# A change to a kernel

A Trainium2 kernel in raw Bass. Each change is traced through the code before it is run; then its result is given, and at the end why.

## The inputs

From the reference program:

~~~python
kernel_name = 'mk_vit_tower_d2_tok_img512_r4_c2bea9'
~~~

The reference program's inputs, by name, type and shape:

~~~text
x: float32 [32, 3, 96, 96]
L0_tok_W_main: float32 [64, 768]
L0_tok_b_main: float32 [64]
L0_tok_W_sx: float32 [16, 768]
L0_tok_b_sx: float32 [16]
L0_tok_W_sy: float32 [16, 768]
L0_tok_b_sy: float32 [16]
L0_tok_ln_g: float32 [128]
L0_tok_ln_b: float32 [128]
L0_attn_Wq: float32 [128, 128]
L0_attn_Wk: float32 [128, 128]
L0_attn_Wv: float32 [128, 128]
L0_attn_Wo: float32 [128, 128]
L0_attn_W1: float32 [512, 128]
L0_attn_b1: float32 [512]
L0_attn_W2: float32 [128, 512]
L0_attn_b2: float32 [128]
L0_attn_g1: float32 [128]
L0_attn_be1: float32 [128]
L0_attn_g2: float32 [128]
L0_attn_be2: float32 [128]
L0_ffn_W1: float32 [128, 128]
L0_ffn_b1: float32 [128]
L0_ffn_W2: float32 [128, 128]
L0_ffn_b2: float32 [128]
L1_attn_K1_w: float32 [128, 128]
L1_attn_K1_b: float32 [128]
L1_attn_Q1_w: float32 [128, 128]
L1_attn_K2_w: float32 [128, 128]
L1_attn_K2_b: float32 [128]
L1_attn_Q2_w: float32 [128, 128]
L1_attn_V_w: float32 [128, 128]
L1_attn_lambda_q1: float32 [8, 1]
L1_attn_lambda_k1: float32 [8, 1]
L1_attn_lambda_q2: float32 [8, 1]
L1_attn_lambda_k2: float32 [8, 1]
L1_attn_gn_w: float32 [128]
L1_attn_gn_b: float32 [128]
L1_attn_out_w: float32 [128, 128]
L1_attn_out_b: float32 [128]
L1_ffn_ln1_g: float32 [128]
L1_ffn_ln1_b: float32 [128]
L1_ffn_wq: float32 [128, 128]
L1_ffn_wk: float32 [128, 128]
L1_ffn_wv: float32 [128, 128]
L1_ffn_wo: float32 [128, 128]
L1_ffn_ln2_g: float32 [128]
L1_ffn_ln2_b: float32 [128]
L1_ffn_wr: float32 [128, 64]
L1_ffn_w1: float32 [64, 128, 512]
L1_ffn_b1: float32 [64, 512]
L1_ffn_w2: float32 [64, 512, 128]
L1_ffn_b2: float32 [64, 128]
~~~

## The kernel

This version passes the check below. Parts that the changes do not touch are left out, as marked.

~~~python
from contextlib import ExitStack
import numpy as np
import concourse.bass as bass
from concourse import mybir
ALU = mybir.AluOpType
ACT = mybir.ActivationFunctionType
F32 = mybir.dt.float32
BF16 = mybir.dt.bfloat16
U32 = mybir.dt.uint32
AX_X = mybir.AxisListType.X
D = 128
H = 8
HD = D // H
QUADS = 4
IMG = 32
CH, PX, GRID = 3, 16, 6
SEQ = GRID * GRID
T = IMG * SEQ
NB = 4
IB = IMG // NB
TB = T // NB
TP = 96
TPB = TB // TP
NT = T // TP
PAIRS = IB // 2
HALF = 64
SROWS = HALF + SEQ
F0 = 512
FC = F0 // D
E, FF = 64, 512
# ... lines 31 to 39 stand in the diff
NOWHERE = 1.0e6
GSIZE = D // 4 * SEQ
# ... lines 42 to 48 stand in the diff
BLOCKS = {}
_at = 0
for _name, _n in (("tok", 6), ("L0_attn_Wq", 1), ("L0_attn_Wq_rot", 1), ("L0_attn_Wk", 1), ("L0_attn_Wk_rot", 1),
                  ("L0_attn_Wv", 1), ("L0_attn_Wo", 1), ("L0_attn_W1", FC), ("L0_attn_W2", FC),
# ... lines 53 to 64 left out
def constants():
    c = np.zeros((D, CONST_COLS), np.float32)
    def put(name, value):
        a, n = CONST[name]
        value = np.asarray(value, np.float32)
        c[:value.shape[0], a:a + n] = value
# ... lines 71 to 81 left out
    put("parity", np.stack([(f // HD) % 2 == 0, (f // HD) % 2 == 1], 1))
    half = HD // 2
    inv = (np.float32(1.0) / np.float32(10000.0) ** (np.arange(0, HD, 2, dtype=np.float32) / np.float32(HD)))
    angle = (np.arange(SEQ, dtype=np.float32)[:, None] * inv.astype(np.float32)[None, :]).astype(np.float32)
    d = f % HD
# ... lines 87 to 99 stand in the diff
    put = {"const": constants()}
    x = ins["x"].reshape(NB, IB, CH, GRID, PX, GRID, PX).transpose(2, 4, 6, 0, 1, 3, 5)
    put["patches"] = x.reshape(6, D, NB, TB).transpose(1, 2, 0, 3)
    hp = PX // 2
# ... lines 104 to 119 left out
    bias = np.stack([np.stack([ins["L0_tok_b_sx" if q < 2 else "L0_tok_b_sy"], ins["L0_tok_b_main"][PX * q:PX * q + PX]])
# ... lines 121 to 130 left out
ORDER_FOUND = """
# ... lines 132 to 148 left out
    dif_sums2:2 gn_sum:1 moe_turn:0 dif_mix:2 gn_center:1 dif_v:3 gn_var:1 gn_rstd:1 gn_apply:1 dif_scores:3
    dif_out:1 moe_norm_a:1 dif_flip:2 moe_norm_b:1 dif_scores2:3 dif_pv:2 moe_qk:0 dif_sums:3 moe_turn:1 gn_sum:2
    dif_sums2:3 gn_center:2 moe_qk:1 dif_mix:3 moe_v:0 dif_flip:3 gn_var:2 gn_rstd:2 gn_apply:2 moe_scores:0
    dif_pv:3 dif_out:2 moe_v:1 gn_sum:3 moe_norm_a:2 moe_sums:0 gn_center:3 moe_norm_b:2 moe_scores:1 dif_base:3
# ... lines 153 to 162 stand in the diff
JOBS = {"tok_z": 1, "tok_shift": 1, "tok_turn": 1,
        "src_turn": 1, "rope_qk": 4, "rope_v": 2, "rope_flip": PAIRS, "rope_pv": 1, "rope_out": 1,
# ... lines 165 to 199 stand in the diff
    out_count_stages = ("rope_out", "net_out", "mix_out", "dif_out", "moe_out")
    def counts(names):
        found = {}
        for stage, b in ORDER:
# ... lines 204 to 206 left out
    normed_count = {(s.split("_")[0], b): n for (s, b), n in counts([p + "_norm_b" for p in normed_parts]).items()}
# ... lines 208 to 215 left out
    with ctx:
        def sb(name, shape, dt=F32):
            return ctx.enter_context(nc.sbuf_tensor(name, shape, dt))
        def sem(name):
            return ctx.enter_context(nc.semaphore(name))
        SC = PAIRS * 2 * SEQ
        scores = ctx.enter_context(nc.psum_tensor("scores", [D, QUADS, 512], F32))
        banks = [ctx.enter_context(nc.psum_tensor(f"bank{i}", [D, 512], F32)) for i in range(4)]
        bank_full = [sem(f"bank{i}_full") for i in range(4)]
        ring = sb("ring", [D, RING, 1024])
        cst = sb("cst", [D, CONST_COLS])
        def const(name, rows=D):
            a, n = CONST[name]
            return cst[0:rows, a:a + n]
        work = sb("work", [D, WORK])
        class Share:
            def __init__(self):
                self.at = 0
            def take(self, shape, dt=F32):
                n = int(np.prod(shape))
                a = work[:, self.at:self.at + n]
                self.at += n
                assert self.at <= WORK, self.at
                names = "abcdef"[:len(shape)]
                return a.rearrange(f"p ({' '.join(names)}) -> p {' '.join(names)}", **dict(zip(names, shape)))
# ... lines 241 to 249 left out
        second.at = max(second.at, first.at)
        qT = second.take([2, 2, TB])
        kT = second.take([2, TB])
        rot_a = second.take([2, TB])
        rot_b = second.take([2, TB])
# ... lines 255 to 265 stand in the diff
        rows = sb("rows", [TP, len(ROWS), D])
        cols = sb("cols", [D, NCOLS])
        tok_bias = cols[:, NCOLS - 1:NCOLS]
        net_bias = cols[:, len(COLS):len(COLS) + FC]
# ... lines 270 to 273 left out
        b1T = sb("b1T", [D, FC, E])
        b2nat = sb("b2nat", [E, D])
        h = sb("h", [TP, NT, D])
        src = sb("src", [TP, NT, D])
        mid = sb("mid", [TP, NT, D])
        norm = sb("norm", [TP, NT, D])
# ... lines 280 to 294 left out
        gate = sb("gate", [TP, NT, 4])
        oh = sb("oh", [TP, NT, 2, E])
        oh_both = sb("oh_both", [TP, NT, E], BF16)
        run = sb("run", [TP, NB + 1, E], BF16)
        before16 = sb("before16", [TP, TP], BF16)
        ones16 = sb("ones16", [TP, TP], BF16)
        cum = sb("cum", [TP, TPB, 2, E])
# ... lines 302 to 335 stand in the diff
        def fill(pe, job):
            n = job_number[job]
            if n >= 4:
                name, count = taken(jobs[n - 4])
                pe.wait_ge(S[name], count)
            return banks[n % 4]
        def filled(job):
            return bank_full[job_number[job] % 4]
        def read(eng, job):
            n = job_number[job]
            eng.wait_ge(bank_full[n % 4], n // 4 + 1)
            return banks[n % 4]
        def taken(job):
            stage, b, i = job
            part = stage.split("_")[0]
            at = {"rope": 0, "dif": 1, "moe": 2}.get(part, 0) * NB + b
            if stage.endswith("_turn") and part in turned_parts:
                return "x_turned", turned_count[part, b]
            if stage in ("rope_v", "dif_v", "moe_v"):
                return "v_ready", 4 * at + 2 * i + 2
            if stage in ("rope_flip", "dif_flip", "moe_flip"):
                return "pT_ready", PAIRS * at + i + 1
            if stage in ("rope_pv", "dif_pv", "moe_pv"):
                return "ctx_ready", at + 1
            if stage in out_count_stages:
                return "out_added", out_count[stage, b]
            return {
                "tok_z": ("z_biased", b + 1), "tok_shift": ("tok_added", b + 1), "tok_turn": ("tok_back", b + 1),
                "rope_qk": ("rot_parts", 4 * b + i + 1),
                "net_in": ("hid_ready", FC * b + i + 1), "mix_in": ("hid_ready", FC * NB + b + 1),
                "dif_qk": ("k_ready", 2 * NB + 4 * b + i + 1) if i % 2 else ("q_ready", NB + 2 * b + i // 2 + 1),
# ... lines 367 to 375 stand in the diff
                self.eng, self.s, self.n = eng, s, 0
            def step(self, ins):
                ins.then_inc(self.s, 1)
                self.n += 1
            def link(self, ins):
                self.step(ins)
                self.eng.wait_ge(self.s, self.n)
            def settle(self):
                self.eng.wait_ge(self.s, self.n)
        def block_of(name, i=0):
            return wT[:, BLOCKS[name][0] + i, :]
        def row(name):
            return rows[:, ROWS.index(name), :].unsqueeze(1).broadcast_to([TP, TPB, D])
# ... lines 389 to 391 left out
        def tiles(t, b):
            return t[:, TPB * b:TPB * b + TPB, :]
# ... lines 394 to 401 left out
        def _(sp):
            sp.dma_start(cst[:, :], ins["const"]).then_inc(S["const_in"], 16)
            sp.dma_start(wT[:, 0:6, :], ins["weights"][:, 0:6, :]).then_inc(S["patch_weights_in"], 16)
            sp.dma_start(cols[:, :], ins["cols"]).then_inc(S["patch_weights_in"], 16)
            for b in range(NB):
                sp.dma_start(patchT[:, b, :, :], ins["patches"][:, b, :, :]).then_inc(x_in[b], 16)
                if b == 1:
                    sp.dma_start(rows[:, :, :], ins["rows"].partition_broadcast(TP).rearrange("p (n c) -> p n c", c=D)).then_inc(S["rows_in"], 16)
                if b == 2:
                    sp.dma_start(wT[:, 6:NBLOCKS, :], ins["weights"][:, 6:NBLOCKS, :]).then_inc(S["weights_in"], 16)
            sp.dma_start(lambdas[:, :, :], ins["lambdas"].partition_broadcast(SROWS).rearrange("p (n h) -> p n h", h=H)
                         ).then_inc(S["lambdas_in"], 16)
# ... lines 414 to 427 stand in the diff
            for b in range(NB):
                sp.wait_ge(S["final_ready"], b + 1)
                sp.dma_start(out.rearrange("i s c -> (i s) c").rearrange("(n p) c -> p n c", p=TP)[:, TPB * b:TPB * b + TPB, :],
                             tiles(res, b)).then_inc(S["stored"], 16)
            sp.wait_ge(S["stored"], 16 * NB)
        @block.gpsimd
# ... lines 434 to 439 stand in the diff
            pool.memset(vd[:, :, :, :], 0.0).then_inc(S["v_pads"], 1)
            pool.wait_ge(S["const_in"], 16)
            pool.tensor_copy(before16[:, :], const("before", TP)).then_inc(S["before_made"], 1)
            pool.wait_ge(S["before_made"], 1)
# ... lines 444 to 448 left out
            def rsqrt(b, twice=False):
# ... lines 450 to 460 left out
                if not twice:
                    pool.tensor_tensor(n, n, r, ALU.mult).then_inc(S["rstd_ready"], 1)
# ... lines 463 to 469 left out
            for stage, b in ORDER:
# ... lines 471 to 486 left out
                if stage == "tok_norm_a" and b == NB - 1:
                    pool.wait_ge(S["z_biased"], NB)
                    pool.memset(probs[:, :, :, :, :, SEQ:HALF], 0.0).then_inc(S["probs_pads"], 1)
                if stage == "tok_norm_b":
                    pool.wait_ge(S["normed"], normed_count["tok", b])
# ... lines 492 to 494 left out
                    pool.tensor_tensor(tiles(h, b), tiles(h, b), row("L0_tok_ln_b"), ALU.add).then_inc(S["h_norm"], 1)
                if stage == "x2_norm_b":
                    pool.wait_ge(S["normed"], normed_count["x2", b])
                    st.link(pool.tensor_tensor(tiles(norm, b), tiles(norm, b), row("L0_attn_g2"), ALU.mult))
                    pool.tensor_tensor(tiles(norm, b), tiles(norm, b), row("L0_attn_be2"), ALU.add).then_inc(S["x2_ready"], 1)
                if stage in ("mix_base", "dif_base"):
                    pool.wait_ge(S["var"], var_of[name + "_norm_a", b])
                    pool.tensor_tensor(tiles(mid, b), tiles(h, b), row("L0_ffn_b2" if stage[0] == "m" else "L1_attn_out_b"), ALU.add
                                       ).then_inc(S["base_ready"], 1)
                if stage == "rt_gate":
                    pool.wait_ge(S["picked"], b + 1)
                    pool.wait_ge(S["run_ready"], b + 1)
                    g = TPB * b
                    st.link(pool.tensor_tensor(run[:, b + 1, :], run[:, b, :], oh_both[:, g, :], ALU.add))
                    for i in range(1, TPB):
                        last = pool.tensor_tensor(run[:, b + 1, :], run[:, b + 1, :], oh_both[:, g + i, :], ALU.add)
                        if i < TPB - 1:
# ... lines 512 to 526 stand in the diff
                if stage == "rt_store":
                    pool.wait_ge(S["out_added"], out_count["moe_out", b])
                    pool.tensor_tensor(tiles(h, b), tiles(h, b), tiles(src, b), ALU.add).then_inc(S["h_summed"], 1)
                if stage == "rope_qk":
                    pool.wait_ge(S["rot_parts"], 4 * b + 2)
                    pool.tensor_tensor(qT[:, b % 2, 0, :], rot_a[:, 0, :], rot_b[:, 0, :], ALU.add).then_inc(S["q_ready"], 1)
                    pool.wait_ge(S["rot_parts"], 4 * b + 4)
                    pool.tensor_tensor(kT[:, b % 2, :], rot_a[:, 1, :], rot_b[:, 1, :], ALU.add).then_inc(S["k_full"], 1)
                if stage in ("rope_sums", "moe_sums", "dif_sums", "dif_sums2"):
# ... lines 536 to 538 left out
                    if stage[:3] != "dif" and flips >= 2:
                        pool.wait_ge(S["pT_ready"], PAIRS * (flips - 1))
# ... lines 541 to 556 left out
                if stage == "x1_affine":
                    if b == 0:
                        pool.wait_ge(S["zero_in"], 32)
                    pool.wait_ge(S["normed"], normed_count["x1", b])
# ... lines 561 to 591 stand in the diff
                return nc.tensor.matmul(o, a, b, start=start, stop=stop)
            def turn(stage, b):
                job = (stage, b, 0)
                o = fill(pe, job)
                source = src if stage == "src_turn" else norm
                pe.wait_ge(S["normed"], normed_count[stage.split("_")[0], b])
                for i in range(TPB):
                    last = nc.tensor.transpose(o[:, TP * i:TP * i + TP], source[:, TPB * b + i, :], const("ident")[0:TP, 0:TP])
                last.then_inc(filled(job), 1)
            def features(job, w, b, n=None):
                o = fill(pe, job)
                x = x_of(job[0], b) if job[0] in ("net_in", "mix_in") else xTp[:, b % 2, 0:IB, 0:SEQ]
                mm(o[:, 0:TB], w, x).then_inc(filled(job), 1)
            def tokens(job, lhs, rhs_list, width=D):
# ... lines 606 to 609 left out
                last.then_inc(filled(job), 1)
            def values(stage, b, w):
                for half in range(2):
                    job = (stage, b, half)
                    o = fill(pe, job)
                    for i in range(IB // 2):
                        at = IB // 2 * half + i
# ... lines 617 to 658 left out
            for stage, b in ORDER:
# ... lines 660 to 751 left out
                elif stage == "moe_scores":
                    pe.wait_ge(S["q_ready"], 3 * NB + b + 1)
                    pe.wait_ge(S["k_ready"], 6 * NB + 2 * (b + 1))
                    score(score_n, b, 0)
                    score_n += 1
                elif stage == "rt_logits":
# ... lines 758 to 760 left out
                    pe.wait_ge(S["x_turned"], turned_count["rt", b])
                    tokens((stage, b, 0), lambda k, i: x_of(stage, b)[:, TP * i:TP * i + TP], [wr[:, :]], width=E)
                elif stage == "rt_count":
                    pe.wait_ge(S["picked"], b + 1)
                    pe.wait_ge(S["run_ready"], b + 1)
                    job = (stage, b, 0)
                    o = fill(pe, job)
                    for i in range(TPB):
                        to = o[0:TP, E * i:E * i + E]
                        mm(to, before16[:, :], oh_both[:, TPB * b + i, :], start=True, stop=False)
                        for j in range(i):
# ... lines 772 to 819 stand in the diff
                return nc.scalar.activation(o, i, f, **kw)
            flip_n = 0
            soft_n = 0
            v_n = 0
            for stage, b in ORDER:
                name = stage.split("_")[0]
                tok = slice(TB * b, TB * b + TB)
                if stage == "rope_v" and b == NB - 1:
                    act.wait_ge(S["lam_ready"], 1)
                    go(lambdas[:, 0:2, :], lambdas[:, 0:2, :], ACT.Exp).then_inc(S["lam_ready"], 1)
                if stage == "tok_z":
# ... lines 831 to 834 left out
                    go(zraw[:, tok], o[:, 0:TB]).then_inc(S["z_raw"], 1)
                    go(tokT[:, tok], o[:, 0:TB], ACT.Identity, bias=tok_bias[:, 0:1]).then_inc(S["z_biased"], 1)
                elif stage == "tok_turn":
                    o = read(act, (stage, b, 0))
                    go(tiles(h, b), o[0:TP, 0:TPB * D].rearrange("p (n c) -> p n c", c=D)).then_inc(S["tok_back"], 1)
# ... lines 840 to 873 left out
                elif stage in ("rope_v", "dif_v", "moe_v"):
                    if v_n == 0:
                        act.wait_ge(S["v_pads"], 1)
                    for half in range(2):
# ... lines 878 to 880 left out
                        for a in range(2):
# ... lines 882 to 885 left out
                            ins_ = go(v5[:, i0 + a:i0 + a + n], o5[:, 0:n])
                            if a and half:
                                ins_ = go(v5[:, 0], o5[:, n])
                            ins_.then_inc(S["v_ready"], 1)
                            v_n += 1
                elif stage in ("dif_qk", "moe_qk"):
                    if stage == "dif_qk" and b == 0:
                        act.wait_ge(S["mask_ready"], 4)
                    for j in range(JOBS[stage]):
# ... lines 895 to 897 left out
                        if j % 2 == 0:
                            ins_ = go(qT[:, b % 2, s, :], o[:, 0:TB])
                            ins_.then_inc(S["q_ready"], 1)
                        else:
                            for a in range(2):
                                if stage == "dif_qk":
                                    ins_ = go(kM[:, b % 2, s, a, :], o[:, 0:TB], ACT.Identity, scale=const("parity")[:, a:a + 1],
                                              bias=masked_bias[:, s, a:a + 1])
                                else:
                                    ins_ = go(kM[:, b % 2, s, a, :], o[:, 0:TB], ACT.Identity, scale=const("parity")[:, a:a + 1])
# ... lines 908 to 913 left out
                elif stage in ("rope_flip", "dif_flip", "moe_flip"):
                    for p in range(PAIRS):
# ... lines 916 to 918 left out
                        go(pT[:, flip_n % 2, :, p, :, :], both).then_inc(S["pT_ready"], 1)
                    flip_n += 1
                elif stage in ("rope_pv", "dif_pv", "moe_pv"):
                    o = read(act, (stage, b, 0))
                    go(ctxT[:, tok], o[:, 0:TB]).then_inc(S["ctx_ready"], 1)
                elif stage == "gn_center":
                    act.wait_ge(S["gn_centred"], b + 1)
                    go(gn_q[:, b % 2, :], ctxT[:, tok], ACT.Square).then_inc(S["square_ready"], 1)
                elif stage == "gn_apply":
                    act.wait_ge(S["gn_scaled"], b + 1)
                    go(ctxT[:, tok], ctxT[:, tok], ACT.Identity, bias=col("L1_attn_gn_b")).then_inc(S["square_ready"], 1)
                elif stage == "net_in":
                    for m in range(0, FC):
                        job = (stage, b, m)
                        o = read(act, job)
                        go(hid[:, m, b % 2, :], o[:, 0:TB], ACT.Relu, bias=net_bias[:, m:m + 1]).then_inc(S["hid_ready"], 1)
                elif stage == "mix_in":
                    job = (stage, b, 0)
                    o = read(act, job)
                    go(hid[:, 0, b % 2, :], o[:, 0:TB], ACT.Gelu, bias=col("L0_ffn_b1")).then_inc(S["hid_ready"], 1)
                elif stage == "rt_logits":
                    o = read(act, (stage, b, 0))
                    go(tiles(lg, b), o[0:TP, 0:TPB * E].rearrange("p (n e) -> p n e", e=E)).then_inc(S["logits_back"], 1)
                elif stage == "rt_gate":
# ... lines 943 to 962 stand in the diff
            st = Steps(dve, S["dve_step"])
            v.memset(scores[:, :, :], 0.0).then_inc(S["scores_zero"], 1)
            moments_n = 0
# ... lines 966 to 982 left out
            for stage, b in ORDER:
# ... lines 984 to 990 left out
                    v.tensor_tensor(lambdas[:, 1, :], lambdas[:, 2, :], lambdas[:, 3, :], ALU.mult).then_inc(S["lam_ready"], 1)
# ... lines 992 to 1097 left out
                    v.tensor_scalar(gn_s[:, 1, im], o[:, 0:IB], 1.0 / GSIZE, None, ALU.mult).then_inc(S["gn_mean_back"], 1)
# ... lines 1099 to 1105 left out
                elif stage == "gn_rstd":
                    o = read(dve, ("gn_var", b, 0))
                    v.tensor_scalar(gn_s[:, 3, im], o[:, 0:IB], 1.0 / GSIZE, None, ALU.mult).then_inc(S["gn_back"], 1)
# ... lines 1109 to 1113 left out
                elif stage == "rt_logits":
# ... lines 1115 to 1118 left out
                    v.tensor_tensor(gate[:, t, 3], top[:, t, 1], top[:, t, 0], ALU.subtract).then_inc(S["logits_ready"], 1)
# ... lines 1120 to 1123 left out
                    st.link(v.tensor_tensor(oh[:, t, :, :], const("iota_e", TP).unsqueeze(1).unsqueeze(1).broadcast_to([TP, TPB, 2, E]),
                                            top_f[:, t, :].unsqueeze(3).broadcast_to([TP, TPB, 2, E]), ALU.is_equal))
                    v.tensor_tensor(oh_both[:, t, :], oh[:, t, 0, :], oh[:, t, 1, :], ALU.add).then_inc(S["picked"], 1)
                elif stage == "rt_gate":
                    dve.wait_ge(S["gate_exp"], b + 1)
                    st.link(v.tensor_scalar(gate[:, t, 3], gate[:, t, 2], 1.0, None, ALU.add))
# ... lines 1130 to 1135 stand in the diff
                    st.link(v.tensor_tensor(cum[:, :, :, :], cnt, oh[:, t, :, :], ALU.mult))
                    v.tensor_reduce(pos[:, t, :], cum[:, :, :, :], AX_X, ALU.add).then_inc(S["placed"], 1)
                    dve.wait_ge(S["placed"], b + 1)
# ... lines 1139 to 1192 stand in the diff
                v.tensor_tensor(res[:, t, :], res[:, t, :], y[:, :, D:2 * D], ALU.add).then_inc(S["final_ready"], 1)
def kernel(**inputs):
    import numpy as _np
# ... lines 1196 to 1208 left out
~~~

## The check

Each version is built for the chip and then run in the instruction-level simulator with its race detector on. The run must end, and the outputs must be finite and agree with the reference within bounds. A version can fail by a data race, a semaphore race, a deadlock, NaN or inf, wrong values, a read of memory that it has not written, or a refusal by the build. The simulator fills memory that was never written with NaN and refuses most reads of bytes that still belong to an earlier tile.

## Change 1, to the kernel above

~~~diff
--- before.py
+++ after.py
@@ -31,9 +31,12 @@
 CAP = 2 * (T * 2 // E)
 SLOTS = E * CAP
 ST = SLOTS // D
-WIN = 96
+XW = D + 2
 RING = 11
-NG = 6
+CHUNKS = (2, 6, 8, 8, 8, 8, 8, 8, 8)
+NX = 4
+NY = 8
+LAG = 2
 WORK = 17088
 EPS = 1e-5
 BEYOND = 8192.0
@@ -42,7 +45,7 @@
 CONST = {}
 _at = 0
 for _name, _n in (("ident", D), ("swap", D), ("order", D), ("group", D), ("parity", 2), ("cos", SEQ), ("sin", SEQ),
-                  ("iota_e", E), ("iota_lo", D), ("iota_hi", ST), ("before", TP), ("ids", 2 * NT)):
+                  ("iota_e", E), ("before", TP), ("ids", 2 * NT)):
     CONST[_name] = (_at, _n)
     _at += _n
 CONST_COLS = _at
@@ -87,13 +90,11 @@
     put("cos", np.cos(angle)[:, d % half].T)
     put("sin", (np.sin(angle)[:, d % half] * np.where(d < half, -1.0, 1.0)).T)
     put("iota_e", np.tile(np.arange(E), (D, 1)))
-    put("iota_lo", np.tile(np.arange(D), (D, 1)))
-    put("iota_hi", np.tile(np.arange(ST), (D, 1)))
     t = np.arange(TP)
     put("before", t[:, None] < t[None, :])
     ids = np.zeros((TP, NT, 2))
     for k in range(2):
-        ids[:, :, k] = 2 * (np.arange(NT)[None, :] * TP + t[:, None]) + k + 1
+        ids[:, :, k] = 2 * (np.arange(NT)[None, :] * TP + t[:, None]) + k
     put("ids", ids.reshape(TP, -1))
     return c
 def packed(ins):
@@ -153,10 +154,10 @@
     moe_flip:0 gn_var:3 gn_rstd:3 moe_sums:1 moe_pv:0 gn_apply:3 moe_out:0 moe_turn:2 rt_norm_a:0 rt_norm_b:0
     dif_out:3 moe_norm_a:3 moe_flip:1 moe_qk:2 rt_turn:0 moe_pv:1 rt_store:0 moe_norm_b:3 moe_v:2 moe_out:1
     moe_turn:3 rt_norm_a:1 rt_logits:0 rt_gate:0 moe_qk:3 rt_norm_b:1 rt_store:1 moe_scores:2 rt_count:0 rt_gm:0
-    rt_turn:1 moe_v:3 moe_sums:2 moe_scores:3 rt_map:0 moe_flip:2 moe_sums:3 rt_logits:1 rt_gate:1 moe_pv:2
+    rt_turn:1 moe_v:3 moe_sums:2 moe_scores:3 moe_flip:2 moe_sums:3 rt_logits:1 rt_gate:1 moe_pv:2
     moe_out:2 moe_flip:3 rt_norm_a:2 rt_count:1 rt_norm_b:2 moe_pv:3 moe_out:3 rt_gm:1 rt_norm_a:3 rt_turn:2
-    rt_logits:2 rt_store:2 rt_map:1 rt_gate:2 rt_count:2 rt_norm_b:3 rt_turn:3 rt_gm:2 rt_logits:3 rt_gate:3
-    rt_map:2 rt_count:3 rt_gm:3 rt_map:3 rt_store:3
+    rt_logits:2 rt_store:2 rt_gate:2 rt_count:2 rt_norm_b:3 rt_turn:3 rt_gm:2 rt_logits:3 rt_gate:3
+    rt_count:3 rt_gm:3 rt_store:3
 """
 def plan():
     return [tuple((w.split(":")[0], int(w.split(":")[1]))) for w in ORDER_FOUND.split()]
@@ -165,35 +166,17 @@
         "x1_turn": 1, "net_in": FC, "net_out": 1, "mix_turn": 1, "mix_in": 1, "mix_out": 1,
         "dif_turn": 1, "dif_qk": 4, "dif_v": 2, "dif_flip": PAIRS, "dif_pv": 1, "gn_sum": 1, "gn_var": 1, "dif_out": 1,
         "moe_turn": 1, "moe_qk": 2, "moe_v": 2, "moe_flip": PAIRS, "moe_pv": 1, "moe_out": 1,
-        "rt_turn": 1, "rt_logits": 1, "rt_count": 1, "rt_map": 1}
+        "rt_turn": 1, "rt_logits": 1, "rt_count": 1}
 def build(nc, ins, out):
     ORDER = plan()
     job_number = {}
     for stage, b in ORDER:
         for i in range(JOBS.get(stage, 0)):
             job_number[stage, b, i] = len(job_number)
-    moe_order = []
-    turned = 0
-    returned = 0
-    for b in range(NB + 1):
-        moe_order += [("bias_turn", b)] * (b < NB) + [("bias", b - 1)] * (b > 0)
-    for e in range(E + 1):
-        if e < E:
-            need = min(ST, (min(e + 3, E - 1) * CAP + WIN - 1) // D + 1)
-            while turned < need:
-                moe_order.append(("take", turned))
-                turned += 1
-            moe_order.append(("hidden", e))
-        if e >= 1:
-            moe_order.append(("expert", e - 1))
-            while (returned + 1) * D <= (e - 1) * CAP:
-                moe_order.append(("give", returned))
-                returned += 1
-    while returned < ST:
-        moe_order.append(("give", returned))
-        returned += 1
-    for kind, i in moe_order:
-        job_number[kind, i, 0] = len(job_number)
+    chunk_of = [c for c, n in enumerate(CHUNKS) for _ in range(n)]
+    chunk_at = [sum(CHUNKS[:c]) for c in range(len(CHUNKS) + 1)]
+    assert len(chunk_of) == E
+    soft_total = sum(s in ("rope_scores", "dif_scores", "dif_scores2", "moe_scores") for s, _ in ORDER)
     jobs = list(job_number)
     turned_parts = ("src", "x1", "mix", "dif", "moe", "rt")
     normed_parts = ("tok", "x2") + turned_parts
@@ -255,11 +238,10 @@
         kM = second.take([2, 2, 2, TB])
         vd = second.take([2, IB, D])
         third = Share()
-        xe = third.take([SLOTS + WIN])
-        yT = third.take([SLOTS])
-        hT = third.take([3, FC, WIN])
-        got = third.take([NG, D])
-        ys = third.take([4, D])
+        xrows = third.take([E, XW])
+        xe = third.take([NX, CAP])
+        hT = third.take([NX, FC, CAP])
+        ys = third.take([NY, D])
         gmT = third.take([NB, TB])[0:E]
         wT = sb("wT", [D, NBLOCKS, D])
         wr = sb("wr", [D, E])
@@ -302,34 +284,30 @@
         pos = sb("pos", [TP, NT, 2])
         flat = sb("flat", [TP, NT, 2])
         far = sb("far", [TP, NT, 2])
-        flat_u = sb("flat_u", [TP, 3, NT, 2], U32)
-        flat_f = sb("flat_f", [TP, 2, NT, 2])
+        flat_u = sb("flat_u", [TP, NT, 2], U32)
         kept = sb("kept", [TP, NT, 2])
         kept_gate = sb("kept_gate", [TP, NT, 2])
-        lo1 = sb("lo1", [TP, TPB, 2, D])
-        hi1 = sb("hi1", [TP, TPB, 2, ST])
-        pay = sb("pay", [TP, TPB, 2, 2 * ST])
+        xrow = sb("xrow", [TP, 2, TPB, 2, XW])
+        blank = sb("blank", [D, XW])
         gm = sb("gm", [TP, NT, E])
-        smap = sb("smap", [D, 2 * ST])
-        smap2 = sb("smap2", [D, 2, ST])
-        put_u = sb("put_u", [D, ST], U32)
-        get_u = sb("get_u", [D, 2, ST], U32)
-        x2d = nc.dram_tensor("x2_rows", [T, D], F32, kind="Internal").ap()
+        put_u = sb("put_u", [CAP, E], U32)
+        xslot = nc.dram_tensor("slot_rows", [SLOTS, XW], F32, kind="Internal").ap()
         ytok = nc.dram_tensor("expert_rows", [2 * T, D], F32, kind="Internal").ap()
         names = """const_in patch_weights_in rows_in weights_in lambdas_in late_in zero_in tok_back v_pads probs_pads scores_zero
             tri_made before_made z_raw z_biased tok_added h_norm var rstd_ready
             normed x_turned rot_parts q_ready k_full k_ready v_ready s_full exp_in exp_done sums_ready
             probs_ready map_scaled ctx_ready gn_stat gn_back gn_ready out_added affine_ready hid_ready
-            mask_ready x2_stored logits_ready picked mapped map_added run_ready hi_ready paid split map_ready xe_ready h_full yT_ready ys_ready
-            x2_ready base_ready h_summed src_ready stored gm_ready gmT_ready bias_added lam_ready square_ready pT_ready gn_mean_back gn_centred
+            mask_ready logits_ready picked run_ready slot_ready gate_in blank_made blank_sent put_ready xe_ready h_in h_full y_full ys_ready
+            x2_ready base_ready h_summed src_ready stored gm_ready gm_turned gmT_ready bias_full bias_added lam_ready square_ready pT_ready gn_mean_back gn_centred
             gn_scaled half_scaled logits_back placed gate_exp dve_step pool_step final_ready
            """.split()
         S = {n: sem(n) for n in names}
         back_in = [sem(f"back_in{b}") for b in range(NB)]
+        slots_sent = [sem(f"slots_sent{b}") for b in range(NB)]
         x_in = [sem(f"x_in{b}") for b in range(NB)]
         w_here = [sem(f"expert_here{i}") for i in range(RING)]
-        got_here = [sem(f"got{i}") for i in range(NG)]
-        ys_gone = [sem(f"ys_gone{i}") for i in range(4)]
+        rows_here = [sem(f"rows_here{i}") for i in range(len(CHUNKS))]
+        ys_gone = [sem(f"ys_gone{i}") for i in range(NY)]
         def bank(job):
             n = job_number[job]
             return banks[n % 4]
@@ -367,9 +345,6 @@
                 "moe_qk": ("k_ready", 6 * NB + 2 * b + 2) if i % 2 else ("q_ready", 3 * NB + b + 1),
                 "gn_sum": ("gn_mean_back", b + 1), "gn_var": ("gn_back", b + 1),
                 "rt_logits": ("logits_back", b + 1), "rt_count": ("placed", b + 1),
-                "rt_map": ("map_added", b + 1),
-                "take": ("xe_ready", b + 1), "hidden": ("h_full", b + 1), "expert": ("yT_ready", b + 1),
-                "give": ("ys_ready", b + 1), "bias_turn": ("gmT_ready", b + 1), "bias": ("bias_added", b + 1),
             }[stage]
         class Steps:
             def __init__(self, eng, s):
@@ -414,14 +389,23 @@
             sp.dma_start(wr[:, :], ins["router"]).then_inc(S["late_in"], 16)
             sp.dma_start(b1T[:, :, :], ins["b1"]).then_inc(S["late_in"], 16)
             sp.dma_start(b2nat[:, :], ins["b2"]).then_inc(S["late_in"], 16)
-            for e in range(E):
+            for e in range(RING):
+                sp.dma_start(ring[:, e, :], ins["experts"][e]).then_inc(w_here[e], 16)
+            sp.wait_ge(S["blank_made"], 1)
+            sp.dma_start(xslot.rearrange("(p n) c -> p n c", p=D), blank[:, :].unsqueeze(1).broadcast_to([D, ST, XW])
+                         ).then_inc(S["blank_sent"], 16)
+            for b in range(NB):
+                sp.wait_ge(slots_sent[b], 16 * 2 * TPB)
+            for c in range(len(CHUNKS)):
+                at = slice(chunk_at[c], chunk_at[c + 1])
+                sp.dma_start(xrows[0:CAP, at, :], xslot.rearrange("(e s) c -> s e c", s=CAP)[:, at, :]).then_inc(rows_here[c], 16)
+            for e in range(RING, E):
                 s = e % RING
-                if e >= RING:
-                    sp.wait_ge(S["yT_ready"], e - RING + 1)
+                sp.wait_ge(S["ys_ready"], e - RING + 1)
                 sp.dma_start(ring[:, s, :], ins["experts"][e]).then_inc(w_here[s], 16)
-            sp.wait_ge(S["yT_ready"], E)
-            for i in range(4):
-                sp.wait_ge(ys_gone[i], 16 * (ST // 4))
+            sp.wait_ge(S["ys_ready"], E)
+            for i in range(NY):
+                sp.wait_ge(ys_gone[i], 16 * (E // NY))
             for b in range(NB):
                 sp.dma_start(back_of(b), ytok.rearrange("(n p k) c -> p n (k c)", p=TP, k=2)[:, TPB * b:TPB * b + TPB, :]
                              ).then_inc(back_in[b], 16)
@@ -434,6 +418,8 @@
         def _(pool):
             st = Steps(pool, S["pool_step"])
             st.step(pool.memset(minus_half[:, :], -0.5))
+            st.link(pool.memset(blank[:, :], 0.0))
+            pool.memset(blank[:, D:D + 1], NOWHERE).then_inc(S["blank_made"], 1)
             st.step(pool.memset(xTp[:, :, :, :], 0.0))
             pool.memset(run[:, 0, :], 0.0).then_inc(S["run_ready"], 1)
             st.step(pool.memset(ones16[:, :], 1.0))
@@ -512,15 +498,26 @@
                             st.link(last)
                     last.then_inc(S["run_ready"], 1)
                 if stage == "rt_count":
+                    pool.wait_ge(S["normed"], normed_count["rt", b])
                     t = slice(TPB * b, TPB * b + TPB)
-                    pool.wait_ge(S["hi_ready"], b + 1)
-                    ids = const("ids", TP).rearrange("p (n k) -> p n k", k=2)[:, t, :].unsqueeze(3).broadcast_to([TP, TPB, 2, ST])
-                    st.step(pool.tensor_tensor(pay[:, :, :, 0:ST], hi1[:, :, :, :], ids, ALU.mult))
-                    pool.tensor_tensor(pay[:, :, :, ST:2 * ST], hi1[:, :, :, :], gate[:, t, 0:2].unsqueeze(3).broadcast_to([TP, TPB, 2, ST]),
-                                       ALU.mult).then_inc(S["paid"], 1)
+                    st.link(pool.tensor_tensor(tiles(mid, b), tiles(norm, b), row("L1_ffn_ln2_g"), ALU.mult))
+                    if b >= 2:
+                        pool.wait_ge(slots_sent[b - 2], 16 * 2 * TPB)
+                    st.step(pool.tensor_copy(xrow[:, b % 2, :, :, D], const("ids", TP).rearrange("p (n k) -> p n k", k=2)[:, t, :]))
+                    st.link(pool.tensor_tensor(xrow[:, b % 2, :, :, 0:D], tiles(mid, b).unsqueeze(2).broadcast_to([TP, TPB, 2, D]),
+                                               row("L1_ffn_ln2_b").unsqueeze(2).broadcast_to([TP, TPB, 2, D]), ALU.add))
+                    if b == 0:
+                        pool.wait_ge(S["blank_sent"], 16)
+                    pool.wait_ge(S["gate_in"], b + 1)
+                    pool.wait_ge(S["slot_ready"], b + 1)
+                    for n in range(TPB):
+                        for k in range(2):
+                            pool.indirect_dma_start(out=xslot[:, :], out_offset=bass.IndirectOffsetOnAxis(ap=flat_u[:, TPB * b + n, k:k + 1], axis=0),
+                                                    in_=xrow[:, b % 2, n, k, :], in_offset=None, bounds_check=SLOTS - 1, oob_is_err=False
+                                                    ).then_inc(slots_sent[b], 16)
                 if stage == "rt_gm":
                     t = slice(TPB * b, TPB * b + TPB)
-                    pool.wait_ge(S["hi_ready"], b + 1)
+                    pool.wait_ge(S["slot_ready"], b + 1)
                     st.link(pool.tensor_tensor(kept_gate[:, t, :], gate[:, t, 0:2], kept[:, t, :], ALU.mult))
                     st.link(pool.tensor_tensor(oh[:, t, :, :], oh[:, t, :, :], kept_gate[:, t, :].unsqueeze(3).broadcast_to([TP, TPB, 2, E]), ALU.mult))
                     pool.tensor_tensor(gm[:, t, :], oh[:, t, 0, :], oh[:, t, 1, :], ALU.add).then_inc(S["gm_ready"], 1)
@@ -561,31 +558,12 @@
                     st.link(pool.tensor_tensor(tiles(mid, b), tiles(norm, b), row("L0_attn_g1"), ALU.mult))
                     st.link(pool.tensor_tensor(tiles(mid, b), tiles(mid, b), row("L0_attn_be1"), ALU.add))
                     pool.tensor_tensor(tiles(mid, b), tiles(mid, b), row("L0_attn_b2"), ALU.add).then_inc(S["affine_ready"], 1)
-                if stage == "rt_store":
-                    pool.wait_ge(S["normed"], normed_count["rt", b])
-                    st.link(pool.tensor_tensor(tiles(mid, b), tiles(norm, b), row("L1_ffn_ln2_g"), ALU.mult))
-                    st.link(pool.tensor_tensor(tiles(mid, b), tiles(mid, b), row("L1_ffn_ln2_b"), ALU.add))
-                    pool.dma_start(x2d.rearrange("(n p) c -> p n c", p=TP)[:, TPB * b:TPB * b + TPB, :], tiles(mid, b)
-                                   ).then_inc(S["x2_stored"], 16)
-            pool.wait_ge(S["map_ready"], 1)
-            pool.wait_ge(S["x2_stored"], 16 * NB)
-            gathered = 0
-            def gather(i):
-                if i >= NG:
-                    pool.wait_ge(S["xe_ready"], i - NG + 1)
-                pool.indirect_dma_start(out=got[:, i % NG, :], out_offset=None, in_=x2d[:, :],
-                                        in_offset=bass.IndirectOffsetOnAxis(ap=get_u[:, 1, i:i + 1], axis=0)
-                                        ).then_inc(got_here[i % NG], 16)
-            for kind, i in moe_order:
-                if kind == "take":
-                    while gathered < min(ST, i + 3):
-                        gather(gathered)
-                        gathered += 1
-                if kind == "give":
-                    pool.wait_ge(S["ys_ready"], i + 1)
-                    pool.indirect_dma_start(out=ytok[:, :], out_offset=bass.IndirectOffsetOnAxis(ap=put_u[:, i:i + 1], axis=0),
-                                            in_=ys[:, i % 4, :], in_offset=None, bounds_check=2 * T - 1, oob_is_err=False
-                                            ).then_inc(ys_gone[i % 4], 16)
+            for e in range(E):
+                pool.wait_ge(S["put_ready"], chunk_of[e] + 1)
+                pool.wait_ge(S["ys_ready"], e + 1)
+                pool.indirect_dma_start(out=ytok[:, :], out_offset=bass.IndirectOffsetOnAxis(ap=put_u[:, e:e + 1], axis=0),
+                                        in_=ys[0:CAP, e % NY, :], in_offset=None, bounds_check=2 * T - 1, oob_is_err=False
+                                        ).then_inc(ys_gone[e % NY], 16)
         @block.tensor
         def _(pe):
             def mm(o, a, b, start=True, stop=True):
@@ -772,48 +750,66 @@
                             mm(to, ones16[:, :], oh_both[:, TPB * b + j, :], start=False, stop=False)
                         last = mm(to, ones16[:, :], run[:, b, :], start=False, stop=True)
                     last.then_inc(filled(job), 1)
-                elif stage == "rt_map":
-                    pe.wait_ge(S["mapped"], b + 1)
-                    pe.wait_ge(S["paid"], b + 1)
-                    job = (stage, b, 0)
-                    o = fill(pe, job)
-                    for i in range(TPB):
-                        for k in range(2):
-                            last = mm(o[:, 0:2 * ST], lo1[:, i, k, :], pay[:, i, k, :],
-                                      start=(i == 0 and k == 0), stop=(i == TPB - 1 and k == 1))
-                    last.then_inc(filled(job), 1)
-            for kind, i in moe_order:
-                job = (kind, i, 0)
-                o = fill(pe, job)
-                if kind == "take":
-                    pe.wait_ge(got_here[i % NG], 16 * (i // NG + 1))
-                    nc.tensor.transpose(o[:, 0:D], got[:, i % NG, :], const("ident")).then_inc(filled(job), 1)
-                elif kind == "hidden":
-                    e, s = i, i % RING
-                    pe.wait_ge(S["xe_ready"], min(ST, (e * CAP + WIN - 1) // D + 1))
-                    pe.wait_ge(w_here[s], 16 * (e // RING + 1))
-                    for c in range(FC):
-                        last = mm(o[:, WIN * c:WIN * c + WIN], ring[:, s, D * c:D * c + D], xe[:, CAP * e:CAP * e + WIN])
-                    last.then_inc(filled(job), 1)
-                elif kind == "expert":
-                    e, s = i, i % RING
-                    pe.wait_ge(S["h_full"], e + 1)
-                    for c in range(FC):
-                        last = mm(o[:, 0:WIN], ring[:, s, FF + D * c:FF + D * c + D], hT[:, e % 3, c, :], start=(c == 0), stop=(c == FC - 1))
-                    last.then_inc(filled(job), 1)
-                elif kind == "give":
-                    pe.wait_ge(S["yT_ready"], min(E, -(-(i + 1) * D // CAP)))
-                    nc.tensor.transpose(o[:, 0:D], yT[:, D * i:D * i + D], const("ident")).then_inc(filled(job), 1)
-                elif kind == "bias_turn":
-                    pe.wait_ge(S["gm_ready"], NB)
-                    for t in range(TPB):
-                        last = nc.tensor.transpose(o[0:E, TP * t:TP * t + TP], gm[:, TPB * i + t, :], const("ident")[0:TP, 0:TP])
-                    last.then_inc(filled(job), 1)
-                elif kind == "bias":
-                    pe.wait_ge(S["gmT_ready"], i + 1)
-                    for t in range(TPB):
-                        last = mm(o[0:TP, D * t:D * t + D], gmT[:, i, TP * t:TP * t + TP], b2nat[:, :])
-                    last.then_inc(filled(job), 1)
+            def bias_turn(b):
+                pe.wait_ge(S["gm_ready"], b + 1)
+                if b >= 1:
+                    pe.wait_ge(S["gmT_ready"], b)
+                for i in range(TPB):
+                    last = nc.tensor.transpose(scores[0:E, 3, TP * i:TP * i + TP], gm[:, TPB * b + i, :], const("ident")[0:TP, 0:TP])
+                last.then_inc(S["gm_turned"], 1)
+            def bias(b, o):
+                pe.wait_ge(S["gmT_ready"], b + 1)
+                for i in range(TPB):
+                    last = mm(o[0:TP, D * i:D * i + D], gmT[:, b, TP * i:TP * i + TP], b2nat[:, :])
+                last.then_inc(S["bias_full"], 1)
+            def x_turn(e):
+                pe.wait_ge(rows_here[chunk_of[e]], 16)
+                if e >= 2:
+                    pe.wait_ge(S["xe_ready"], e - 1)
+                nc.tensor.transpose(banks[2 + e % 2][:, 0:CAP], xrows[0:CAP, e, 0:D], const("ident")[0:CAP, 0:CAP]
+                                    ).then_inc(bank_full[2 + e % 2], 1)
+            pe.wait_ge(S["exp_in"], soft_total)
+            for b in range(4):
+                jobs_left = [n for n in range(len(jobs)) if n % 4 == b]
+                name, count = taken(jobs[jobs_left[-1]])
+                pe.wait_ge(S[name], count)
+            bias_turn(0)
+            bias_turn(1)
+            bias(0, banks[0])
+            bias_turn(2)
+            bias(1, banks[1])
+            pe.wait_ge(S["bias_added"], 1)
+            bias(2, banks[0])
+            x_turn(0)
+            x_turn(1)
+            for e in range(E + LAG):
+                if e + 2 < E:
+                    x_turn(e + 2)
+                f = e - LAG
+                if e < E:
+                    pe.wait_ge(S["xe_ready"], e + 1)
+                    pe.wait_ge(w_here[e % RING], 16 * (e // RING + 1))
+                    if e >= 3:
+                        pe.wait_ge(S["h_full"], e - 2)
+                if f >= 0:
+                    pe.wait_ge(S["h_full"], f + 1)
+                    pe.wait_ge(S["bias_added"], min(f + 2, 3))
+                    if f >= 2:
+                        pe.wait_ge(S["ys_ready"], f - 1)
+                for c in range(FC):
+                    if e < E:
+                        last = mm(scores[:, e % 3, CAP * c:CAP * c + CAP], ring[:, e % RING, D * c:D * c + D], xe[:, e % NX, :])
+                        if c == FC - 1:
+                            last.then_inc(S["h_in"], 1)
+                    if f >= 0:
+                        last = mm(banks[f % 2][0:CAP, 0:D], hT[:, f % NX, c, :], ring[:, f % RING, FF + D * c:FF + D * c + D],
+                                  start=(c == 0), stop=(c == FC - 1))
+                        if c == FC - 1:
+                            last.then_inc(S["y_full"], 1)
+                if e == 0:
+                    bias_turn(3)
+                if e == 1:
+                    bias(3, scores[:, 3, :])
         @block.scalar
         def _(act):
             def go(o, i, f=ACT.Copy, **kw):
@@ -943,20 +939,13 @@
                     act.wait_ge(S["logits_ready"], b + 1)
                     t = slice(TPB * b, TPB * b + TPB)
                     go(gate[:, t, 2], gate[:, t, 3], ACT.Exp).then_inc(S["gate_exp"], 1)
-            for kind, i in moe_order:
-                job = (kind, i, 0)
-                if kind == "hidden":
-                    if i >= 3:
-                        act.wait_ge(S["yT_ready"], i - 2)
-                    o = read(act, job)
-                    for c in range(FC):
-                        ins_ = go(hT[:, i % 3, c, 0:CAP], o[:, WIN * c:WIN * c + CAP], ACT.Gelu_apprx_tanh, bias=b1T[:, c, i:i + 1])
-                    ins_.then_inc(S["h_full"], 1)
-                elif kind == "give":
-                    if i >= 4:
-                        act.wait_ge(ys_gone[i % 4], 16 * (i // 4))
-                    o = read(act, job)
-                    go(ys[:, i % 4, :], o[:, 0:D], ACT.Identity, scale=smap[:, ST + i:ST + i + 1]).then_inc(S["ys_ready"], 1)
+            for e in range(E):
+                if e >= NX:
+                    act.wait_ge(S["y_full"], e - NX + 1)
+                act.wait_ge(S["h_in"], e + 1)
+                for c in range(FC):
+                    ins_ = go(hT[:, e % NX, c, :], scores[:, e % 3, CAP * c:CAP * c + CAP], ACT.Gelu_apprx_tanh, bias=b1T[:, c, e:e + 1])
+                ins_.then_inc(S["h_full"], 1)
         @block.vector
         def _(dve):
             v = nc.vector
@@ -1130,6 +1119,9 @@
                     st.step(v.tensor_scalar(flat[:, t, :], top_f[:, t, :], float(CAP), None, ALU.mult))
                     st.link(v.reciprocal(gate[:, t, 0], gate[:, t, 3]))
                     st.link(v.tensor_tensor(gate[:, t, 1], gate[:, t, 2], gate[:, t, 0], ALU.mult))
+                    if b >= 2:
+                        dve.wait_ge(slots_sent[b - 2], 16 * 2 * TPB)
+                    v.tensor_copy(xrow[:, b % 2, :, :, D + 1], gate[:, t, 0:2]).then_inc(S["gate_in"], 1)
                 elif stage == "rt_count":
                     o = read(dve, (stage, b, 0))
                     cnt = o[0:TP, 0:TPB * E].rearrange("p (n e) -> p n e", e=E).unsqueeze(2).broadcast_to([TP, TPB, 2, E])
@@ -1139,54 +1131,51 @@
                     st.step(v.tensor_scalar(far[:, t, :], pos[:, t, :], float(CAP), BEYOND, ALU.is_ge, ALU.mult))
                     st.step(v.tensor_scalar(kept[:, t, :], pos[:, t, :], float(CAP), None, ALU.is_lt))
                     st.link(v.tensor_tensor(flat[:, t, :], flat[:, t, :], pos[:, t, :], ALU.add))
-                    st.link(v.tensor_tensor(flat_u[:, 0, t, :], flat[:, t, :], far[:, t, :], ALU.add))
-                    st.step(v.tensor_scalar(flat_u[:, 1, t, :], flat_u[:, 0, t, :], 127, None, ALU.bitwise_and))
-                    st.link(v.tensor_scalar(flat_u[:, 2, t, :], flat_u[:, 0, t, :], 7, None, ALU.logical_shift_right))
-                    v.tensor_copy(flat_f[:, :, t, :], flat_u[:, 1:3, t, :]).then_inc(S["split"], 1)
-                    dve.wait_ge(S["split"], b + 1)
-                    if b >= 1:
-                        dve.wait_ge(S["map_added"], b)
-                    v.tensor_tensor(hi1[:, :, :, :], const("iota_hi", TP).unsqueeze(1).unsqueeze(1).broadcast_to([TP, TPB, 2, ST]),
-                                    flat_f[:, 1, t, :].unsqueeze(3).broadcast_to([TP, TPB, 2, ST]), ALU.is_equal).then_inc(S["hi_ready"], 1)
-                    v.tensor_tensor(lo1[:, :, :, :], const("iota_lo", TP).unsqueeze(1).unsqueeze(1).broadcast_to([TP, TPB, 2, D]),
-                                    flat_f[:, 0, t, :].unsqueeze(3).broadcast_to([TP, TPB, 2, D]), ALU.is_equal).then_inc(S["mapped"], 1)
-                elif stage == "rt_map":
-                    o = read(dve, (stage, b, 0))
-                    if b == 0:
-                        last = v.tensor_copy(smap[:, :], o[:, 0:2 * ST])
-                    else:
-                        last = v.tensor_tensor(smap[:, :], smap[:, :], o[:, 0:2 * ST], ALU.add)
-                    last.then_inc(S["map_added"], 1)
-            dve.wait_ge(S["map_added"], NB)
-            st.step(v.memset(xe[:, SLOTS:SLOTS + WIN], 0.0))
-            st.step(v.memset(hT[:, :, :, CAP:WIN], 0.0))
-            st.settle()
-            st.step(v.tensor_scalar(smap2[:, 0, :], smap[:, 0:ST], 0.0, NOWHERE, ALU.is_equal, ALU.mult))
-            st.step(v.tensor_scalar(get_u[:, 0, :], smap[:, 0:ST], 1.0, 1.0, ALU.max, ALU.subtract))
-            st.settle()
-            st.step(v.tensor_tensor(smap2[:, 1, :], smap2[:, 0, :], smap[:, 0:ST], ALU.add))
-            st.step(v.tensor_scalar(get_u[:, 1, :], get_u[:, 0, :], 1, None, ALU.logical_shift_right))
-            st.settle()
-            v.tensor_scalar(put_u[:, :], smap2[:, 1, :], 1.0, None, ALU.subtract).then_inc(S["map_ready"], 1)
-            for kind, i in moe_order:
-                job = (kind, i, 0)
-                if kind == "take":
-                    o = read(dve, job)
-                    v.tensor_copy(xe[:, D * i:D * i + D], o[:, 0:D]).then_inc(S["xe_ready"], 1)
-                elif kind == "expert":
-                    o = read(dve, job)
-                    v.tensor_copy(yT[:, CAP * i:CAP * i + CAP], o[:, 0:CAP]).then_inc(S["yT_ready"], 1)
-                elif kind == "bias_turn":
-                    o = read(dve, job)
-                    v.tensor_copy(gmT[:, i, :], o[0:E, 0:TB]).then_inc(S["gmT_ready"], 1)
-                elif kind == "bias":
-                    dve.wait_ge(S["h_summed"], NB)
-                    o = read(dve, job)
-                    t = slice(TPB * i, TPB * i + TPB)
-                    v.tensor_tensor(h[:, t, :], o[0:TP, 0:TPB * D].rearrange("p (n c) -> p n c", c=D), h[:, t, :], ALU.add
-                                    ).then_inc(S["bias_added"], 1)
+                    v.tensor_tensor(flat_u[:, t, :], flat[:, t, :], far[:, t, :], ALU.add).then_inc(S["slot_ready"], 1)
+            def bias_in(b):
+                dve.wait_ge(S["gm_turned"], b + 1)
+                v.tensor_copy(gmT[:, b, :], scores[0:E, 3, 0:TB]).then_inc(S["gmT_ready"], 1)
+            def bias_add(b, o):
+                t = slice(TPB * b, TPB * b + TPB)
+                dve.wait_ge(S["h_summed"], b + 1)
+                dve.wait_ge(S["bias_full"], b + 1)
+                v.tensor_tensor(h[:, t, :], o[0:TP, 0:TPB * D].rearrange("p (n c) -> p n c", c=D), h[:, t, :], ALU.add
+                                ).then_inc(S["bias_added"], 1)
+            def x_in_place(e):
+                if e >= NX:
+                    dve.wait_ge(S["h_in"], e - NX + 1)
+                i = 2 + e % 2
+                dve.wait_ge(bank_full[i], len([n for n in range(len(jobs)) if n % 4 == i]) + e // 2 + 1)
+                v.tensor_copy(xe[:, e % NX, :], banks[i][:, 0:CAP]).then_inc(S["xe_ready"], 1)
+            bias_in(0)
+            bias_in(1)
+            bias_add(0, banks[0])
+            bias_in(2)
+            bias_add(1, banks[1])
+            bias_add(2, banks[0])
+            x_in_place(0)
+            x_in_place(1)
+            for e in range(E + LAG):
+                if e + 2 < E:
+                    x_in_place(e + 2)
+                if e < E and e == chunk_at[chunk_of[e]]:
+                    at = slice(e, chunk_at[chunk_of[e] + 1])
+                    dve.wait_ge(rows_here[chunk_of[e]], 16)
+                    v.tensor_copy(put_u[:, at], xrows[0:CAP, at, D]).then_inc(S["put_ready"], 1)
+                f = e - LAG
+                if f >= 0:
+                    if f >= NY:
+                        dve.wait_ge(ys_gone[f % NY], 16 * (f // NY))
+                    dve.wait_ge(S["y_full"], f + 1)
+                    v.tensor_scalar(ys[0:CAP, f % NY, :], banks[f % 2][0:CAP, 0:D], xrows[0:CAP, f, D + 1:D + 2], None, ALU.mult
+                                    ).then_inc(S["ys_ready"], 1)
+                if e == 0:
+                    bias_in(3)
+                if e == 1:
+                    bias_add(3, scores[:, 3, :])
             for b in range(NB):
                 t = slice(TPB * b, TPB * b + TPB)
+                dve.wait_ge(S["bias_added"], b + 1)
                 dve.wait_ge(back_in[b], 16)
                 y = back_of(b)
                 st.link(v.tensor_tensor(res[:, t, :], h[:, t, :], y[:, :, 0:D], ALU.add))
~~~

### Trace

**1. Inventory.**
- Constants: WIN and NG go; XW=130, CHUNKS, NX=4, NY=8, LAG=2 arrive. The iota_lo/iota_hi tables go; ids lose their +1.
- ORDER and JOBS lose rt_map; moe_order goes; chunk_of, chunk_at and soft_total arrive.
- `work` third share: xrows, xe[4], hT[4], ys[8], gmT. New SBUF: xrow and blank; flat_u and put_u are reshaped. DRAM: xslot replaces x2d.
- Semaphores: slots_sent, rows_here, gate_in, slot_ready, blank_made/sent, put_ready, h_in, y_full, gm_turned, bias_full.
- SP: 11 ring loads, blank fill, chunk loads, remaining ring loads. Pool: blank, scatters in rt_count, final scatter. PE, ACT and DVE: new expert loops.

**2. Numbers and space.** T=1152, TB=288, TPB=3, CAP=72, SLOTS=4608, ST=36. CHUNKS sum to 2+6+7*8=64, so the assertion holds. Third share: 8320+288+1152+1024+1152=11936, under WORK=17088. Outside it xrow adds 6240 bytes, blank 520 and put_u 112; lo1, hi1, pay, smap, smap2, get_u, flat_f, two thirds of flat_u and 164 constant columns free about 7570. Net growth is negative. The semaphore list gains 16.

**3. Blank rows.** Is blank complete before the DMA? `st.link(pool.memset(blank...))` completes, then column D gets NOWHERE with `blank_made`. SP waits for it; the view is 128 by 36 by 130, exactly 4608 rows. Pool waits `blank_sent` 16 at b=0 before any scatter, so fill and scatter are ordered.

**4. xrow and scatters.** DVE writes column D+1 after gate 0 and 1 are linked; Pool writes columns 0..D. For b=2 both wait `slots_sent[0]` at 96, which is six DMAs times 16. Does DVE's wait in rt_gate:2 cycle? Pool's rt_count:0 needs DVE's rt_count:0, which stands before rt_gate:2 in ORDER; rt_gate:3 needs rt_count:1, also earlier. No cycle. Pool then waits `gate_in` b+1 and `slot_ready` b+1. Shapes are [96,3,2,128] against two broadcasts of that shape; the `mid` product is linked first, `normed` is waited, and rt_norm_b:b precedes rt_count:b for every b.

**5. Indices.** flat = 72e+pos, plus 8192 when pos>=72; a dropped pair is at least 8264, above the bound 4607. Kept slots are unique, so scatters do not share rows. flat is linked before flat_u, and that link's cumulative count also covers far and kept. Ids 0..2303 fit the final bound 2T-1; 1e6 is skipped.

**6. rt_gm.** It multiplies `oh` after `slot_ready`; cum read oh with a link before that. kept is finished too. Ordered.

**7. xrows over old `work` data.** Could SP overwrite attention buffers? SP waits slots_sent[0..3]; slots_sent[3] needs `normed` of rt:3 and rt_count:3, both downstream of moe_out:3 and so of the flips and pv products. Some share members are not printed, but the printed attention ones are finished. All 64 by 72 rows are defined by blank or scatter, so no NaN.

**8. PE entry.** It waits `exp_in` 16 and the taken count of the last job in each bank; earlier jobs of that bank were awaited by `fill`. The increment of exp_in sits in lines left out. The bank waits are printed.

**9. Bias phase.** PE: turn0; turn1 (gmT_ready 1); bias0 in bank 0; turn2 (gmT 2); bias1 in bank 1; bias_added 1; bias2 in bank 0 (gmT 3). DVE: in0, in1, add0, in2, add1, add2. Each wait is met by an earlier item on the other side. turn3 at e=0 waits gmT 3 and DVE answers after x_in_place(2), whose turn precedes it on PE. bias3 at e=1 writes scores bank 3 after gmT_ready 4, so the read of the turn has ended; bank 3 is never e%3.

**10. Suspect wait.** `pe.wait_ge(S["bias_added"], min(f + 2, 3))` gives 2 for f=0, yet banks[0] last held bias2, whose read is the third increment. Does expert 0 overwrite it? At e=2 PE has already waited `xe_ready` 3. DVE raises that after bias_add(2) in its queue, and ScalarE/VectorE queues are strict FIFO, with a later op starting only once the pipe has emptied, as the Trainium skill's page on VectorE describes. bias_add(2) has therefore read its PSUM input when x_in_place(0) increments. For f=1 bank 1 needs 2 and gets 3. Closed by xe_ready.

**11. x ring.** x_turn(e) into bank 2+e%2 waits xe_ready e-1, so turn e-2 was copied. DVE waits the old job count plus e//2+1, matching one increment per job. x_in_place(4) waits h_in 1, so xe slot 0 has been read; x_in_place(63) waits 60, expert 59, the previous user of slot 3.

**12. Hidden and output.** hidden(e) in scores bank e%3 waits h_full e-2, expert e-3. ACT waits h_in e+1, and from e=4 y_full e-3, expert e-4, for its hT slot. expert(f) waits h_full f+1 and ys_ready f-1, so bank f%2 is free. The interleaved groups use different banks, so one `start` cannot clear the other's bits. Operands: lhsT hT [128,72], rhs ring [128,128], output [72,128]: h.T times W2, the earlier product transposed as wanted. ys is scaled per row by the gate in column D+1.

**13. Progress.** At e=10: PE turn 12 needs xe_ready 11, done by DVE in trip 8; expert 8 needs ys_ready 7, DVE trip 8. DVE waits ys_gone[0] 16 for f=8, from Pool's scatter 0. Ring load 11 waits ys_ready 1, produced in trip 2, and it comes after all chunk loads, which need no later event. At e=64 and 65 only experts 62 and 63 run. Slot counts: 8 scatters per ys_gone, and SP waits 128.

**14. Scatter indices and tail.** put_u of a chunk is copied after rows_here and signalled; Pool waits chunk+1. put_ready for chunk c comes at trip c's start, before ys of those experts. SP reads ytok after all ys_gone. The removed `h_summed` NB wait becomes b+1 for each tile; DVE's final adds wait `bias_added`. The removed x2_stored wait on `mid` is replaced by slots_sent.

**15. Weighing.** No fault was followed to a failure. The riskiest access is expert 0 on banks[0] after bias2, closed by the `xe_ready` wait and DVE order. What remains are unprinted lines: the exp_in increments and the first share's members. The forecast is a pass.

Verdict before the run: it passes the check (chance of passing: 84 in 100).

### Result

The version passed the check. It also gave the right result on a Trainium2 chip.

## Why change 1 passed

A near version read memory that it had not written, or went out of bounds:

~~~text
RuntimeError: Attempt to read data for sbuf tensor xrow (id: 49) accessed memory that's partially uninitialized
~~~

From that version to this one (the hunks that bear on the fault; 6 others are left out):

~~~diff
--- before.py
+++ after.py
@@ -32,5 +32,5 @@
 SLOTS = E * CAP
 ST = SLOTS // D
-XW = 132
+XW = D + 2
 RING = 11
 CHUNKS = (2, 6, 8, 8, 8, 8, 8, 8, 8)
~~~

The rule comes from the message and the stated check: every byte a DMA reads must have been written.

The risky access is the scatter source `xrow[:, b % 2, n, k, :]`, which takes the whole row. Three writes fill a row:
- The Pool add fills `0:D`, columns 0 to 127.
- The ids copy fills column `D`, 128.
- The DVE copy `xrow[:, b % 2, :, :, D + 1]` fills 129.

With `XW = D + 2` the row is exactly 130 columns, so nothing is left over. The linked Pool ops and `pool.wait_ge(S["gate_in"], b + 1)` put all three before the scatter.

The near version had `XW = 132`. Columns 130 and 131 of every `xrow` row had no writer, yet the same scatter read them. That fits "sbuf tensor xrow ... partially uninitialized"; the message names the tensor but not the instruction, so the scatter as its reader is likely. Those two columns are used by no later arithmetic: the transpose reads `0:D`, and the index and gate reads take `D` and `D + 1`. `blank` is cleared over its full width at either value, so the fill was never the problem.

Expert 0 on `banks[0]` also holds: PE has waited `xe_ready` 3, which DVE raises after `bias_add(2, banks[0])`.

The trace in hindsight. The forecast was right. Step 4 decided it with "Pool writes columns 0..D" plus DVE's `D+1`, though it did not compare them with `XW`.
False steps:
- Step 2, "gains 16": names net +1, `slots_sent` +4, `rows_here` against `got_here` +3, `ys_gone` +4, so 12.
- Step 10, "starting only once the pipe has emptied": the VectorE page adds that an op that is not held starts earlier. The in-order queue carries the point.
- Step 14, "at trip c's start": it is trip `chunk_at[c]`, 8 for chunk 2. "x2_stored wait on `mid`": that wait guarded the gathers from `x2d`.

Steps 7 and 8 rested on left-out lines (share members, `exp_in` increments); the pass settles both doubts for this program.

To carry over. When a change packs several fields into one row that a DMA sends whole, add up the columns each writer fills and compare the sum with the row width; padding columns need a writer too.
